# A change to a kernel

A Trainium2 kernel in Tile for eight cores. Each change is traced through the code before it is run; then its result is given, and at the end why.

## The inputs

From the reference program:

~~~python
kernel_name = 'mk_seq_preln_d1_jaxref_r4_ec1551'
~~~

The reference program's inputs, by name, type and shape, before any split over the cores:

~~~text
L0_attn_x: bfloat16 [2, 4096, 256]
L0_attn_time_mix_k: bfloat16 [256]
L0_attn_time_mix_v: bfloat16 [256]
L0_attn_time_mix_r: bfloat16 [256]
L0_attn_W_k: bfloat16 [256, 256]
L0_attn_W_v: bfloat16 [256, 256]
L0_attn_W_r: bfloat16 [256, 256]
L0_attn_W_o: bfloat16 [256, 256]
L0_attn_time_decay: bfloat16 [256]
L0_attn_time_first: bfloat16 [256]
L0_ffn_w1_w: bfloat16 [1024, 256]
L0_ffn_w1_s: bfloat16 [1024]
L0_ffn_w2_w: bfloat16 [1024, 256]
L0_ffn_w2_s: bfloat16 [1024]
L0_ffn_h1_w: bfloat16 [1024, 1024]
L0_ffn_h1_s: bfloat16 [1024]
L0_ffn_h2_w: bfloat16 [1024, 1024]
L0_ffn_h2_s: bfloat16 [1024]
L0_ffn_w3_w: bfloat16 [256, 1024]
L0_ffn_w3_s: bfloat16 [256]
~~~

## The kernel

This version passes the check below.

~~~python
import numpy as np
import ml_dtypes
import concourse.bass as bass
from concourse import mybir
F32 = mybir.dt.float32
BF16 = mybir.dt.bfloat16
ACT = mybir.ActivationFunctionType
ALU = mybir.AluOpType
AX = mybir.AxisListType
T = 1024
HALF = 512
GROUPS = [(0, 128), (128, 256), (256, 1024)]
FB = [(0, 128), (128, 256), (256, 512), (512, 768), (768, 1024)]
NEG = -1.0e30
EM30 = float(np.exp(-30.0))
LN_EPS = 1e-5
PFX = "L0_attn_"
FFX = "L0_ffn_"
def input_shard_spec():
    return {"L0_attn_x": ("core_a", None, None)}
def _tables():
    rows = []
    for pid in range(8):
        b, j = pid // 4, pid % 4
        cnt, bias, ok = [], [], []
        for r in range(8):
            for h in range(2):
                end = (r % 4) * T + (h + 1) * HALF
                good = r // 4 == b and end <= j * T
                cnt.append(float(j * T - end) if good else 0.0)
                bias.append(0.0 if good else NEG)
                ok.append(1.0 if good else 0.0)
        rows.append([0.0 if j == 0 else 1.0, 0.0, 0.0, 0.0] + cnt + bias + ok)
    return np.array(rows, dtype=np.float32)
def kernel(tc, ins, outs):
    nc = tc.nc
    x_in = ins["L0_attn_x"]
    out = outs[0]
    groups = [list(range(8))]
    tab_np = _tables()
    ntab = tab_np.shape[1]
    tab_d = nc.inline_tensor(tab_np, name="ranktab")
    rev = np.zeros((2, HALF), dtype=np.float32)
    tt = HALF - 1 - np.arange(HALF)
    rev[0], rev[1] = tt % 256, tt - tt % 256
    rev_d = nc.inline_tensor(rev.astype(ml_dtypes.bfloat16), name="revtab")
    idb_d = nc.inline_tensor(np.eye(128, dtype=np.float32).astype(ml_dtypes.bfloat16), name="idb")
    idf_d = nc.inline_tensor(np.eye(128, dtype=np.float32), name="idf")
    pid = nc.scalar.partition_id()
    j = nc.scalar.snap(pid % 4)
    gpid = nc.gpsimd.partition_id()
    from contextlib import ExitStack
    with ExitStack() as es:
        P1 = es.enter_context(tc.sbuf_pool(name="persist", bufs=1))
        PW = es.enter_context(tc.sbuf_pool(name="work", bufs=2))
        PO = es.enter_context(tc.sbuf_pool(name="work1", bufs=1))
        PA = es.enter_context(tc.tile_pool(name="acc", bufs=4, space=bass.MemoryType.PSUM))
        PT = es.enter_context(tc.tile_pool(name="att", bufs=4, space=bass.MemoryType.PSUM))
        idb = P1.tile([128, 128], BF16, name="idb")
        idf = P1.tile([128, 128], F32, name="idf")
        xs = [P1.tile([128, 2, 256], BF16, name="xs%d" % q) for q in range(4)]
        xh = P1.tile([1, 256], BF16, name="xh")
        tab = P1.tile([128, ntab], F32, name="tab")
        revt = P1.tile([2, HALF], BF16, name="revt")
        wdec2 = P1.tile([2, 256], BF16, name="wdec2")
        vecA = P1.tile([10, 128], BF16, name="vecA")
        vecB = P1.tile([32, 128], BF16, name="vecB")
        s3b = P1.tile([128, 256], BF16, name="s3b")
        def x_tile(t):
            return xs[t // 2][:, t % 2, :]
        def wT(nm, rows, cols):
            t = P1.tile([128, cols // 128, rows], BF16, name="T_" + nm)
            nc.sync.dma_start_transpose(out=t[:], in_=ins[nm][:, :])
            return t
        nc.sync.dma_start(out=idb[:], in_=idb_d[:, :])
        WkT = wT(PFX + "W_k", 256, 256)
        WvT = wT(PFX + "W_v", 256, 256)
        for q in range(4):
            nc.scalar.dma_start(
                out=xs[q][:],
                in_=x_in[0, bass.ds(j * T + q * 256, 256), :].rearrange("(t p) d -> p t d", p=128),
            )
        nc.scalar.dma_start(out=xh[:], in_=x_in[0, bass.ds((j * T + 4095) % 4096, 1), :])
        namesA = [PFX + "time_mix_k", PFX + "time_mix_v", PFX + "time_mix_r", PFX + "time_decay", PFX + "time_first"]
        for q, nm in enumerate(namesA):
            (nc.gpsimd if q < 3 else nc.scalar).dma_start(out=vecA[2 * q:2 * q + 2, :], in_=ins[nm][:].rearrange("(c p) -> c p", p=128))
        nc.gpsimd.dma_start(out=wdec2[:], in_=ins[PFX + "time_decay"][:].unsqueeze(0).to_broadcast([2, 256]))
        nc.gpsimd.dma_start(out=revt[:], in_=rev_d[:, :])
        nc.gpsimd.dma_start(out=tab[:], in_=tab_d[bass.ds(gpid, 1), :].to_broadcast([128, ntab]))
        nc.gpsimd.dma_start(out=idf[:], in_=idf_d[:, :])
        WrT = wT(PFX + "W_r", 256, 256)
        WoT = wT(PFX + "W_o", 256, 256)
        namesB = [FFX + "w1_s", FFX + "w2_s", FFX + "h1_s", FFX + "h2_s"]
        for q, nm in enumerate(namesB):
            nc.gpsimd.dma_start(out=vecB[8 * q:8 * q + 8, :], in_=ins[nm][:].rearrange("(c p) -> c p", p=128))
        nc.gpsimd.dma_start(out=s3b[:], in_=ins[FFX + "w3_s"][:].unsqueeze(0).to_broadcast([128, 256]))
        w1T = wT(FFX + "w1_w", 1024, 256)
        w2T = wT(FFX + "w2_w", 1024, 256)
        mhalf = P1.tile([128, 8], F32, name="mhalf")
        nc.vector.memset(mhalf[:], -0.5)
        def layernorm(srcs, dsts, parts):
            nt = len(srcs)
            st = PW.tile([128, 2, 6], F32, name="st", tag="lnst")
            mv = PW.tile([128, 2, 2], F32, name="mv", tag="lnmv")
            ve = PW.tile([128, 2], F32, name="ve", tag="lnve")
            rs = PW.tile([128, 2], F32, name="rs", tag="lnrs")
            for t in range(nt):
                nc.vector.bn_stats(out=st[0:parts, t, :], in_=srcs[t])
                nc.vector.bn_aggr(out=mv[0:parts, t, :], in_=st[0:parts, t, :])
            nc.vector.tensor_scalar(out=ve[0:parts, 0:nt], in0=mv[0:parts, 0:nt, 1], scalar1=LN_EPS, scalar2=None, op0=ALU.add)
            nc.gpsimd.tensor_tensor(out=rs[0:parts, 0:nt], in0=ve[0:parts, 0:nt], in1=mhalf[0:parts, 0:nt], op=ALU.pow)
            for t in range(nt):
                nc.vector.tensor_scalar(out=dsts[t], in0=srcs[t], scalar1=mv[0:parts, t, 0:1], scalar2=rs[0:parts, t:t + 1],
                                        op0=ALU.subtract, op1=ALU.mult)
        xnT = [P1.tile([128, 2, HALF + 2], BF16, name="xnT%d" % i) for i in range(2)]
        def ln1(q):
            xn = PW.tile([128, 2, 256], BF16, name="xn", tag="xn")
            layernorm([xs[q][:, t, :] for t in range(2)], [xn[:, t, :] for t in range(2)], 128)
            ps = PT.tile([128, 2, 512], BF16, name="tps", tag="att")
            for t in range(2):
                for d in range(2):
                    nc.tensor.transpose(ps[:, d, t * 128:(t + 1) * 128], xn[:, t, d * 128:(d + 1) * 128], idb[:])
            h, o = q // 2, 1 + (q % 2) * 256
            (nc.scalar.copy if q % 2 else nc.vector.tensor_copy)(xnT[h][:, :, o:o + 256], ps[:, :, 0:256])
            if q == 1:
                nc.vector.tensor_copy(xnT[1][:, :, 0:1], ps[:, :, 255:256])
        V = P1.tile([128, 44], F32, name="V")
        omm = P1.tile([128, 8], F32, name="omm")
        c12 = P1.tile([128, 8], F32, name="c12")
        cgl = P1.tile([128, 8], F32, name="cgl")
        wdec = [V[:, 6 + pt:7 + pt] for pt in range(2)]
        mixw = {}
        def vectors_a():
            vps = PT.tile([128, 512], BF16, name="vps", tag="att")
            nc.tensor.transpose(vps[:, 0:10], vecA[:], idb[0:10, 0:10])
            nc.vector.tensor_copy(V[:, 0:10], vps[:, 0:10])
            nc.vector.tensor_scalar(out=omm[:, 0:6], in0=vps[:, 0:6], scalar1=-1.0, scalar2=1.0, op0=ALU.mult, op1=ALU.add)
            nc.vector.tensor_scalar(out=omm[:, 6:8], in0=vps[:, 8:10], scalar1=0.5, scalar2=None, op0=ALU.mult)
        def mix(q, nm, W):
            cur = P1.tile([128, 2, 256], BF16, name="cur_" + nm)
            prv = P1.tile([128, 2, 256], BF16, name="prv_" + nm)
            for d in range(2):
                nc.vector.tensor_scalar(out=cur[:, d, :], in0=W[:, d, :], scalar1=V[:, 2 * q + d:2 * q + d + 1], scalar2=None, op0=ALU.mult)
                nc.vector.tensor_scalar(out=prv[:, d, :], in0=W[:, d, :], scalar1=omm[:, 2 * q + d:2 * q + d + 1], scalar2=None, op0=ALU.mult)
            mixw[nm] = (cur, prv)
        def vectors_b():
            vps = PT.tile([128, 512], BF16, name="vpsb", tag="att")
            nc.tensor.transpose(vps[:, 0:32], vecB[:], idb[0:32, 0:32])
            nc.vector.tensor_copy(V[:, 10:42], vps[:, 0:32])
            nc.vector.tensor_scalar(out=c12[:], in0=V[:, 10:18], scalar1=0.5, scalar2=None, op0=ALU.mult)
            nc.vector.tensor_tensor(out=cgl[:], in0=c12[:], in1=V[:, 18:26], op=ALU.mult)
        def halo():
            xnh = P1.tile([1, 256], BF16, name="xnh")
            layernorm([xh[:]], [xnh[:]], 1)
            ps = PT.tile([128, 2, 512], BF16, name="hps", tag="att")
            for d in range(2):
                nc.tensor.transpose(ps[:, d, 0:1], xnh[:, d * 128:(d + 1) * 128], idb[0:1, 0:1])
            nc.vector.tensor_scalar(out=xnT[0][:, :, 0:1], in0=ps[:, :, 0:1], scalar1=tab[:, 0:1], scalar2=None, op0=ALU.mult)
        kS = P1.tile([128, 2, T], F32, name="kS")
        vS = P1.tile([128, 2, T], BF16, name="vS")
        rS = P1.tile([128, 2, T], BF16, name="rS")
        cat = P1.tile([128, 2, 4], F32, name="cat")
        def proj(h, nm, pt, decay=False):
            cur, prv = mixw[nm]
            ps = PT.tile([128, 512], F32, name="pr", tag="att")
            c = slice(pt * 128, (pt + 1) * 128)
            for d in range(2):
                nc.tensor.matmul(ps[:], lhsT=cur[:, d, c], rhs=xnT[h][:, d, 1:HALF + 1], start=d == 0, stop=False)
                nc.tensor.matmul(ps[:], lhsT=prv[:, d, c], rhs=xnT[h][:, d, 0:HALF], start=False, stop=(d == 1 and not decay))
            if decay:
                nc.tensor.matmul(ps[:], lhsT=wdec2[:, c], rhs=revt[:], start=False, stop=True)
            return ps
        def pre(h):
            nm = PW.tile([128, 2], F32, name="nm", tag="nm")
            s = slice(h * HALF, (h + 1) * HALF)
            for pt in range(2):
                kk = proj(h, "k", pt, decay=True)
                nc.vector.tensor_reduce(out=cat[:, h, pt:pt + 1], in_=kk[:], axis=AX.X, op=ALU.max)
                nc.vector.tensor_scalar(out=nm[:, pt:pt + 1], in0=cat[:, h, pt:pt + 1], scalar1=-1.0, scalar2=None, op0=ALU.mult)
                ex = PW.tile([128, 512], F32, name="ex", tag="ex")
                nc.scalar.activation(ex[:], kk[:], ACT.Exp, bias=nm[:, pt:pt + 1])
                vv = proj(h, "v", pt)
                nc.scalar.copy(vS[:, pt, s], vv[:])
                jk = PW.tile([128, 512], BF16, name="jk", tag="jk")
                nc.vector.scalar_tensor_tensor(out=jk[:], in0=ex[:], scalar=EM30, in1=vv[:],
                                               op0=ALU.max, op1=ALU.mult, accum_out=cat[:, h, 2 + pt:3 + pt])
        def pre2(h):
            s = slice(h * HALF, (h + 1) * HALF)
            for pt in range(2):
                kp = proj(h, "k", pt)
                nc.scalar.copy(kS[:, pt, s], kp[:])
            for pt in range(2):
                rp = proj(h, "r", pt)
                th = PW.tile([128, 512], F32, name="th", tag="ex")
                nc.scalar.activation(th[:], rp[:], ACT.Tanh, scale=0.5)
                nc.gpsimd.tensor_scalar(out=rS[:, pt, s], in0=th[:], scalar1=0.5, scalar2=0.5, op0=ALU.mult, op1=ALU.add)
        NS = 16
        B = P1.tile([128, 2, NS], F32, name="B")
        OK = P1.tile([128, 2, NS], F32, name="OK")
        ps0 = P1.tile([128, 2], F32, name="ps0")
        qs0 = P1.tile([128, 2], F32, name="qs0")
        def state_tables():
            for pt in range(2):
                nc.vector.scalar_tensor_tensor(out=B[:, pt, :], in0=tab[:, 4:4 + NS], scalar=wdec[pt],
                                               in1=tab[:, 4 + NS:4 + 2 * NS], op0=ALU.mult, op1=ALU.add)
                nc.gpsimd.tensor_copy(OK[:, pt, :], tab[:, 4 + 2 * NS:4 + 3 * NS])
        def exchange():
            tp = PT.tile([128, 512], F32, name="xps", tag="att")
            snd = P1.tile([8, 128], F32, name="snd")
            nc.tensor.transpose(tp[0:8, 0:128], cat[:].rearrange("p h s -> p (h s)"), idf[:])
            nc.vector.tensor_copy(snd[:], tp[0:8, 0:128])
            rcv = P1.tile([64, 128], F32, name="rcv")
            with tc.collective(replica_groups=groups, shared_outs=[rcv[:]], sems=1) as cc:
                (sem,) = cc.sems
                inc = cc.remote_dma_broadcast_einops(rcv[:], snd[:], remote_sem=sem, repeat="R p f -> S (R p) f")
                cc.wait_inc(sem, inc, acquire=[rcv[:]])
            bp = PT.tile([128, 512], F32, name="bps", tag="att")
            nc.tensor.transpose(bp[:, 0:64], rcv[:], idf[0:64, 0:64])
            st = bp[:, 0:64].rearrange("p (n s) -> p s n", s=4)
            W = PW.tile([128, 2, NS], F32, name="W", tag="cw")
            E = PW.tile([128, 2, NS], F32, name="E", tag="ce")
            nc.vector.tensor_tensor(out=W[:], in0=st[:, 0:2, :], in1=B[:], op=ALU.add)
            nc.vector.tensor_reduce(out=ps0[:], in_=W[:], axis=AX.X, op=ALU.max)
            nc.vector.tensor_tensor(out=W[:], in0=W[:], in1=ps0[:].unsqueeze(2).to_broadcast([128, 2, NS]), op=ALU.subtract)
            nc.scalar.activation(E[:], W[:], ACT.Exp)
            nc.vector.tensor_copy(Pt[:, :, 0], ps0[:])
            nc.vector.scalar_tensor_tensor(out=E[:], in0=E[:], scalar=EM30, in1=OK[:], op0=ALU.max, op1=ALU.mult)
            nc.vector.tensor_tensor(out=E[:], in0=E[:], in1=st[:, 2:4, :], op=ALU.mult)
            nc.vector.tensor_reduce(out=qs0[:], in_=E[:], axis=AX.X, op=ALU.add)
            nc.vector.tensor_copy(Q[:, :, 0], qs0[:])
        Pt = P1.tile([128, 2, T + 2], F32, name="Pt")
        Q = P1.tile([128, 2, T + 2], BF16, name="Q")
        x1 = P1.tile([128, 8, 256], F32, name="x1")
        xn2T = [P1.tile([128, 2, b - a], BF16, name="xn2T%d" % i) for i, (a, b) in enumerate(FB)]
        GA = [P1.tile([128, 2, 2, b - a], F32, name="GA%d" % i) for i, (a, b) in enumerate(GROUPS)]
        GT = [P1.tile([128, 2, b - a], F32, name="GT%d" % i) for i, (a, b) in enumerate(GROUPS)]
        def weights(g):
            a, b = GROUPS[g]
            n = b - a
            step = min(n, 256)
            for o in range(0, n, step):
                c, e = a + o, a + o + step
                for pt in range(2):
                    nc.vector.tensor_tensor_scan(out=Pt[:, pt, c + 1:e + 1], data0=wdec[pt].to_broadcast([128, step]), data1=kS[:, pt, c:e],
                                                 initial=ps0[:, pt:pt + 1] if c == 0 else Pt[:, pt, c:c + 1], op0=ALU.add, op1=ALU.max)
                for pt in range(2):
                    nc.vector.scalar_tensor_tensor(out=GA[g][:, 0, pt, o:o + step], in0=Pt[:, pt, c:e], scalar=wdec[pt],
                                                   in1=Pt[:, pt, c + 1:e + 1], op0=ALU.add, op1=ALU.subtract)
                nc.vector.tensor_tensor(out=GA[g][:, 1, :, o:o + step], in0=kS[:, :, c:e], in1=Pt[:, :, c + 1:e + 1], op=ALU.subtract)
                eng = nc.gpsimd if g == 2 else nc.vector
                eng.tensor_tensor(out=GT[g][:, :, o:o + step], in0=kS[:, :, c:e], in1=Pt[:, :, c:e], op=ALU.subtract)
            nc.scalar.activation(GA[g][:], GA[g][:], ACT.Exp)
            for pt in range(2):
                nc.scalar.activation(GT[g][:, pt, :], GT[g][:, pt, :], ACT.Tanh, bias=omm[:, 6 + pt:7 + pt], scale=0.5)
        def attend(i):
            a, b = FB[i]
            n = b - a
            g = [q for q, (ga, gb) in enumerate(GROUPS) if ga <= a < gb][0]
            o = a - GROUPS[g][0]
            A, C, TH = GA[g][:, 0, :, o:o + n], GA[g][:, 1, :, o:o + n], GT[g][:, :, o:o + n]
            nc.vector.tensor_scalar(out=A, in0=A, scalar1=EM30, scalar2=None, op0=ALU.max)
            nc.vector.scalar_tensor_tensor(out=C, in0=C, scalar=EM30, in1=vS[:, :, a:b], op0=ALU.max, op1=ALU.mult)
            for pt in range(2):
                nc.vector.tensor_tensor_scan(out=Q[:, pt, a + 1:b + 1], data0=A[:, pt, :], data1=C[:, pt, :],
                                             initial=qs0[:, pt:pt + 1] if a == 0 else Q[:, pt, a:a + 1], op0=ALU.mult, op1=ALU.add)
            SG = PW.tile([128, 2, 256], BF16, name="SG", tag="SG")
            S = PW.tile([128, 2, 256], BF16, name="S", tag="S")
            nc.vector.tensor_scalar(out=SG[:, :, 0:n], in0=TH, scalar1=0.5, scalar2=0.5, op0=ALU.mult, op1=ALU.add)
            nc.vector.tensor_tensor(out=S[:, :, 0:n], in0=vS[:, :, a:b], in1=Q[:, :, a:b], op=ALU.subtract)
            nc.vector.tensor_tensor(out=S[:, :, 0:n], in0=S[:, :, 0:n], in1=SG[:, :, 0:n], op=ALU.mult)
            nc.vector.tensor_tensor(out=S[:, :, 0:n], in0=S[:, :, 0:n], in1=Q[:, :, a:b], op=ALU.add)
            nc.vector.tensor_tensor(out=S[:, :, 0:n], in0=S[:, :, 0:n], in1=rS[:, :, a:b], op=ALU.mult)
            nt, t0 = n // 128, a // 128
            for t in range(nt):
                op = PT.tile([128, 512], F32, name="op", tag="att")
                for d in range(2):
                    nc.tensor.matmul(op[:, 0:256], lhsT=S[:, d, t * 128:(t + 1) * 128], rhs=WoT[:, d, :], start=d == 0, stop=d == 1)
                nc.vector.tensor_tensor(out=x1[:, t0 + t, :], in0=op[:, 0:256], in1=x_tile(t0 + t), op=ALU.add)
            xn = PW.tile([128, 2, 256], BF16, name="xn2", tag="xn")
            layernorm([x1[:, t0 + t, :] for t in range(nt)], [xn[:, t, :] for t in range(nt)], 128)
            tp = PT.tile([128, 2, 512], BF16, name="tps2", tag="att")
            for t in range(nt):
                for d in range(2):
                    nc.tensor.transpose(tp[:, d, t * 128:(t + 1) * 128], xn[:, t, d * 128:(d + 1) * 128], idb[:])
            nc.vector.tensor_copy(xn2T[i][:], tp[:, :, 0:n])
        hid = {}
        def gate(i):
            a, b = FB[i]
            n = b - a
            hA = PW.tile([128, 8, 256], BF16, name="hA", tag="hA")
            hid[i, 0] = hA
            for m in range(8):
                c = slice(m * 128, (m + 1) * 128)
                u = PA.tile([128, 512], F32, name="a", tag="acc")
                g = PA.tile([128, 512], F32, name="g", tag="acc")
                for d in range(2):
                    nc.tensor.matmul(u[:, 0:n], lhsT=w1T[:, d, c], rhs=xn2T[i][:, d, :], start=d == 0, stop=d == 1)
                for d in range(2):
                    nc.tensor.matmul(g[:, 0:n], lhsT=w2T[:, d, c], rhs=xn2T[i][:, d, :], start=d == 0, stop=d == 1)
                th = PW.tile([128, 256], F32, name="fth", tag="fth")
                nc.scalar.activation(th[:, 0:n], u[:, 0:n], ACT.Tanh, scale=c12[:, m:m + 1])
                nc.vector.scalar_tensor_tensor(out=th[:, 0:n], in0=th[:, 0:n], scalar=1.0, in1=u[:, 0:n], op0=ALU.add, op1=ALU.mult)
                nc.vector.scalar_tensor_tensor(out=hA[:, m, 0:n], in0=g[:, 0:n], scalar=cgl[:, m:m + 1], in1=th[:, 0:n], op0=ALU.mult, op1=ALU.mult)
        def hidden(i, lay):
            a, b = FB[i]
            n = b - a
            W, so = ((h1T, 26), (h2T, 34))[lay]
            src = hid[i, lay]
            dst = PW.tile([128, 8, 256], BF16, name="hB", tag="hB%d" % lay)
            hid[i, lay + 1] = dst
            for m in range(8):
                u = PA.tile([128, 512], F32, name="a2", tag="acc")
                for k in range(8):
                    nc.tensor.matmul(u[:, 0:n], lhsT=W[:, k, m * 128:(m + 1) * 128], rhs=src[:, k, 0:n], start=k == 0, stop=k == 7)
                nc.scalar.activation(dst[:, m, 0:n], u[:, 0:n], ACT.Gelu, scale=V[:, so + m:so + m + 1])
        def final(i):
            a, b = FB[i]
            nt, t0 = (b - a) // 128, a // 128
            src = hid[i, 2]
            osb = P1.tile([128, nt, 256], BF16, name="osb%d" % i)
            for t in range(nt):
                u = PA.tile([128, 512], F32, name="a3", tag="acc")
                for k in range(8):
                    nc.tensor.matmul(u[:, 0:256], lhsT=src[:, k, t * 128:(t + 1) * 128], rhs=w3s[:, k, :], start=k == 0, stop=k == 7)
                nc.vector.tensor_tensor(out=osb[:, t, :], in0=u[:, 0:256], in1=x1[:, t0 + t, :], op=ALU.add)
            rcv = P1.tile([128, 8, nt, 256], BF16, name="orcv%d" % i)
            with tc.collective(replica_groups=groups, shared_outs=[rcv[:]], sems=1) as cc:
                (sem,) = cc.sems
                inc = cc.remote_dma_broadcast_einops(rcv[:], osb[:], remote_sem=sem, repeat="R p t f -> S p R t f")
                cc.wait_inc(sem, inc, acquire=[rcv[:]])
            for q in range(2):
                for jj in range(4):
                    r0 = jj * T + a
                    (nc.sync if jj % 2 else nc.scalar).dma_start(
                        out=out[q, r0:r0 + b - a, :].rearrange("(t p) d -> p t d", p=128), in_=rcv[:, q * 4 + jj, :, :])
        ln1(0)
        halo()
        ln1(1)
        vectors_a()
        mix(0, "k", WkT)
        mix(1, "v", WvT)
        pre(0)
        ln1(2)
        ln1(3)
        pre(1)
        mix(2, "r", WrT)
        state_tables()
        exchange()
        pre2(0)
        h1T = wT(FFX + "h1_w", 1024, 1024)
        h2T = wT(FFX + "h2_w", 1024, 1024)
        w3T = wT(FFX + "w3_w", 256, 1024)
        w3s = w3T
        weights(0)
        vectors_b()
        attend(0)
        weights(1)
        pre2(1)
        gate(0)
        hidden(0, 0)
        attend(1)
        for k in range(8):
            nc.gpsimd.tensor_tensor(out=w3s[:, k, :], in0=w3T[:, k, :], in1=s3b[:], op=ALU.mult)
        hidden(0, 1)
        final(0)
        weights(2)
        for i in range(1, len(FB)):
            gate(i)
            hidden(i, 0)
            if i + 1 < len(FB):
                attend(i + 1)
            hidden(i, 1)
            final(i)
~~~

## The check

Each version is built for the chip and then run in the instruction-level simulator with its race detector on. The run must end, and the outputs must be finite and agree with the reference within bounds. A version can fail by a data race, a semaphore race, a deadlock, NaN or inf, wrong values, a read of memory that it has not written, or a refusal by the build. The simulator fills memory that was never written with NaN and refuses most reads of bytes that still belong to an earlier tile. Tile gives a tile its slot at its first write; tiles of one tag take their slots in the order in which the code first writes them, while other ready work may be reordered; a deadlock over slots is found when the kernel is built.

## Change 1, to the kernel above

~~~diff
--- before.py
+++ after.py
@@ -72,58 +72,80 @@
             t = P1.tile([128, cols // 128, rows], BF16, name="T_" + nm)
             nc.sync.dma_start_transpose(out=t[:], in_=ins[nm][:, :])
             return t
+        ENG = mybir.EngineType
         nc.sync.dma_start(out=idb[:], in_=idb_d[:, :])
         WkT = wT(PFX + "W_k", 256, 256)
         WvT = wT(PFX + "W_v", 256, 256)
-        for q in range(4):
+        WrT = wT(PFX + "W_r", 256, 256)
+        WoT = wT(PFX + "W_o", 256, 256)
+        w1T = wT(FFX + "w1_w", 1024, 256)
+        w2T = wT(FFX + "w2_w", 1024, 256)
+        def load_x(q):
             nc.scalar.dma_start(
                 out=xs[q][:],
                 in_=x_in[0, bass.ds(j * T + q * 256, 256), :].rearrange("(t p) d -> p t d", p=128),
             )
+        load_x(0)
         nc.scalar.dma_start(out=xh[:], in_=x_in[0, bass.ds((j * T + 4095) % 4096, 1), :])
-        namesA = [PFX + "time_mix_k", PFX + "time_mix_v", PFX + "time_mix_r", PFX + "time_decay", PFX + "time_first"]
-        for q, nm in enumerate(namesA):
-            (nc.gpsimd if q < 3 else nc.scalar).dma_start(out=vecA[2 * q:2 * q + 2, :], in_=ins[nm][:].rearrange("(c p) -> c p", p=128))
-        nc.gpsimd.dma_start(out=wdec2[:], in_=ins[PFX + "time_decay"][:].unsqueeze(0).to_broadcast([2, 256]))
-        nc.gpsimd.dma_start(out=revt[:], in_=rev_d[:, :])
-        nc.gpsimd.dma_start(out=tab[:], in_=tab_d[bass.ds(gpid, 1), :].to_broadcast([128, ntab]))
-        nc.gpsimd.dma_start(out=idf[:], in_=idf_d[:, :])
-        WrT = wT(PFX + "W_r", 256, 256)
-        WoT = wT(PFX + "W_o", 256, 256)
-        namesB = [FFX + "w1_s", FFX + "w2_s", FFX + "h1_s", FFX + "h2_s"]
-        for q, nm in enumerate(namesB):
-            nc.gpsimd.dma_start(out=vecB[8 * q:8 * q + 8, :], in_=ins[nm][:].rearrange("(c p) -> c p", p=128))
-        nc.gpsimd.dma_start(out=s3b[:], in_=ins[FFX + "w3_s"][:].unsqueeze(0).to_broadcast([128, 256]))
-        w1T = wT(FFX + "w1_w", 1024, 256)
-        w2T = wT(FFX + "w2_w", 1024, 256)
+        for q in range(1, 4):
+            load_x(q)
         mhalf = P1.tile([128, 8], F32, name="mhalf")
+        zero = P1.tile([128, 256], BF16, name="zero")
+        nc.vector.memset(zero[:], 0.0)
         nc.vector.memset(mhalf[:], -0.5)
-        def layernorm(srcs, dsts, parts):
+        def loads_a():
+            namesA = [PFX + "time_mix_k", PFX + "time_mix_v", PFX + "time_mix_r", PFX + "time_decay", PFX + "time_first"]
+            for q, nm in enumerate(namesA):
+                nc.gpsimd.dma_start(out=vecA[2 * q:2 * q + 2, :], in_=ins[nm][:].rearrange("(c p) -> c p", p=128))
+            nc.gpsimd.dma_start(out=wdec2[:], in_=ins[PFX + "time_decay"][:].unsqueeze(0).to_broadcast([2, 256]))
+            nc.gpsimd.dma_start(out=revt[:], in_=rev_d[:, :])
+            nc.gpsimd.dma_start(out=tab[:], in_=tab_d[bass.ds(gpid, 1), :].to_broadcast([128, ntab]))
+        def loads_b():
+            nc.gpsimd.dma_start(out=idf[:], in_=idf_d[:, :])
+            namesB = [FFX + "w1_s", FFX + "w2_s", FFX + "h1_s", FFX + "h2_s"]
+            for q, nm in enumerate(namesB):
+                nc.gpsimd.dma_start(out=vecB[8 * q:8 * q + 8, :], in_=ins[nm][:].rearrange("(c p) -> c p", p=128))
+            nc.gpsimd.dma_start(out=s3b[:], in_=ins[FFX + "w3_s"][:].unsqueeze(0).to_broadcast([128, 256]))
+        def warm(k):
+            for _ in range(2 * k):
+                wp = PT.tile([128, 512], F32, name="wp", tag="att")
+                nc.tensor.matmul(wp[:, 0:256], lhsT=zero[:, 0:128], rhs=zero[:], start=True, stop=True)
+        def ln_stats(srcs, parts):
             nt = len(srcs)
-            st = PW.tile([128, 2, 6], F32, name="st", tag="lnst")
-            mv = PW.tile([128, 2, 2], F32, name="mv", tag="lnmv")
-            ve = PW.tile([128, 2], F32, name="ve", tag="lnve")
-            rs = PW.tile([128, 2], F32, name="rs", tag="lnrs")
+            st = PW.tile([128, 2, 6], F32, name="st", tag="lnst", bufs=4)
+            mv = PW.tile([128, 2, 2], F32, name="mv", tag="lnmv", bufs=4)
+            ve = PW.tile([128, 2], F32, name="ve", tag="lnve", bufs=4)
+            rs = PW.tile([128, 2], F32, name="rs", tag="lnrs", bufs=4)
             for t in range(nt):
                 nc.vector.bn_stats(out=st[0:parts, t, :], in_=srcs[t])
+            for t in range(nt):
                 nc.vector.bn_aggr(out=mv[0:parts, t, :], in_=st[0:parts, t, :])
             nc.vector.tensor_scalar(out=ve[0:parts, 0:nt], in0=mv[0:parts, 0:nt, 1], scalar1=LN_EPS, scalar2=None, op0=ALU.add)
             nc.gpsimd.tensor_tensor(out=rs[0:parts, 0:nt], in0=ve[0:parts, 0:nt], in1=mhalf[0:parts, 0:nt], op=ALU.pow)
-            for t in range(nt):
+            return mv, rs
+        def ln_apply(srcs, dsts, parts, stats):
+            mv, rs = stats
+            for t in range(len(srcs)):
                 nc.vector.tensor_scalar(out=dsts[t], in0=srcs[t], scalar1=mv[0:parts, t, 0:1], scalar2=rs[0:parts, t:t + 1],
                                         op0=ALU.subtract, op1=ALU.mult)
         xnT = [P1.tile([128, 2, HALF + 2], BF16, name="xnT%d" % i) for i in range(2)]
-        def ln1(q):
-            xn = PW.tile([128, 2, 256], BF16, name="xn", tag="xn")
-            layernorm([xs[q][:, t, :] for t in range(2)], [xn[:, t, :] for t in range(2)], 128)
+        def ln1_srcs(q):
+            return [xs[q][:, t, :] for t in range(2)]
+        xn1 = {}
+        def ln1_apply(q, stats):
+            xn1[q] = PW.tile([128, 2, 256], BF16, name="xn", tag="xn")
+            ln_apply(ln1_srcs(q), [xn1[q][:, t, :] for t in range(2)], 128, stats)
+        def ln1_flip(q):
             ps = PT.tile([128, 2, 512], BF16, name="tps", tag="att")
             for t in range(2):
                 for d in range(2):
-                    nc.tensor.transpose(ps[:, d, t * 128:(t + 1) * 128], xn[:, t, d * 128:(d + 1) * 128], idb[:])
+                    nc.tensor.transpose(ps[:, d, t * 128:(t + 1) * 128], xn1[q][:, t, d * 128:(d + 1) * 128], idb[:])
+            return ps
+        def ln1_out(q, ps, copy):
             h, o = q // 2, 1 + (q % 2) * 256
-            (nc.scalar.copy if q % 2 else nc.vector.tensor_copy)(xnT[h][:, :, o:o + 256], ps[:, :, 0:256])
+            copy(xnT[h][:, :, o:o + 256], ps[:, :, 0:256])
             if q == 1:
-                nc.vector.tensor_copy(xnT[1][:, :, 0:1], ps[:, :, 255:256])
+                nc.gpsimd.tensor_copy(xnT[1][:, :, 0:1], xnT[0][:, :, HALF:HALF + 1])
         V = P1.tile([128, 44], F32, name="V")
         omm = P1.tile([128, 8], F32, name="omm")
         c12 = P1.tile([128, 8], F32, name="c12")
@@ -136,12 +158,16 @@
             nc.vector.tensor_copy(V[:, 0:10], vps[:, 0:10])
             nc.vector.tensor_scalar(out=omm[:, 0:6], in0=vps[:, 0:6], scalar1=-1.0, scalar2=1.0, op0=ALU.mult, op1=ALU.add)
             nc.vector.tensor_scalar(out=omm[:, 6:8], in0=vps[:, 8:10], scalar1=0.5, scalar2=None, op0=ALU.mult)
-        def mix(q, nm, W):
+        def mix(q, nm, W, eng):
             cur = P1.tile([128, 2, 256], BF16, name="cur_" + nm)
             prv = P1.tile([128, 2, 256], BF16, name="prv_" + nm)
             for d in range(2):
-                nc.vector.tensor_scalar(out=cur[:, d, :], in0=W[:, d, :], scalar1=V[:, 2 * q + d:2 * q + d + 1], scalar2=None, op0=ALU.mult)
-                nc.vector.tensor_scalar(out=prv[:, d, :], in0=W[:, d, :], scalar1=omm[:, 2 * q + d:2 * q + d + 1], scalar2=None, op0=ALU.mult)
+                for dst, sc in ((cur, V), (prv, omm)):
+                    c = sc[:, 2 * q + d:2 * q + d + 1]
+                    if eng is nc.scalar:
+                        nc.scalar.activation(dst[:, d, :], W[:, d, :], ACT.Copy, scale=c)
+                    else:
+                        eng.tensor_scalar(out=dst[:, d, :], in0=W[:, d, :], scalar1=c, scalar2=None, op0=ALU.mult)
             mixw[nm] = (cur, prv)
         def vectors_b():
             vps = PT.tile([128, 512], BF16, name="vpsb", tag="att")
@@ -149,9 +175,8 @@
             nc.vector.tensor_copy(V[:, 10:42], vps[:, 0:32])
             nc.vector.tensor_scalar(out=c12[:], in0=V[:, 10:18], scalar1=0.5, scalar2=None, op0=ALU.mult)
             nc.vector.tensor_tensor(out=cgl[:], in0=c12[:], in1=V[:, 18:26], op=ALU.mult)
-        def halo():
-            xnh = P1.tile([1, 256], BF16, name="xnh")
-            layernorm([xh[:]], [xnh[:]], 1)
+        xnh = P1.tile([1, 256], BF16, name="xnh")
+        def halo_out():
             ps = PT.tile([128, 2, 512], BF16, name="hps", tag="att")
             for d in range(2):
                 nc.tensor.transpose(ps[:, d, 0:1], xnh[:, d * 128:(d + 1) * 128], idb[0:1, 0:1])
@@ -162,7 +187,7 @@
         cat = P1.tile([128, 2, 4], F32, name="cat")
         def proj(h, nm, pt, decay=False):
             cur, prv = mixw[nm]
-            ps = PT.tile([128, 512], F32, name="pr", tag="att")
+            ps = PA.tile([128, 512], F32, name="pr", tag="acc")
             c = slice(pt * 128, (pt + 1) * 128)
             for d in range(2):
                 nc.tensor.matmul(ps[:], lhsT=cur[:, d, c], rhs=xnT[h][:, d, 1:HALF + 1], start=d == 0, stop=False)
@@ -170,30 +195,29 @@
             if decay:
                 nc.tensor.matmul(ps[:], lhsT=wdec2[:, c], rhs=revt[:], start=False, stop=True)
             return ps
-        def pre(h):
-            nm = PW.tile([128, 2], F32, name="nm", tag="nm")
-            s = slice(h * HALF, (h + 1) * HALF)
-            for pt in range(2):
-                kk = proj(h, "k", pt, decay=True)
-                nc.vector.tensor_reduce(out=cat[:, h, pt:pt + 1], in_=kk[:], axis=AX.X, op=ALU.max)
-                nc.vector.tensor_scalar(out=nm[:, pt:pt + 1], in0=cat[:, h, pt:pt + 1], scalar1=-1.0, scalar2=None, op0=ALU.mult)
-                ex = PW.tile([128, 512], F32, name="ex", tag="ex")
-                nc.scalar.activation(ex[:], kk[:], ACT.Exp, bias=nm[:, pt:pt + 1])
-                vv = proj(h, "v", pt)
-                nc.scalar.copy(vS[:, pt, s], vv[:])
-                jk = PW.tile([128, 512], BF16, name="jk", tag="jk")
-                nc.vector.scalar_tensor_tensor(out=jk[:], in0=ex[:], scalar=EM30, in1=vv[:],
-                                               op0=ALU.max, op1=ALU.mult, accum_out=cat[:, h, 2 + pt:3 + pt])
-        def pre2(h):
-            s = slice(h * HALF, (h + 1) * HALF)
-            for pt in range(2):
-                kp = proj(h, "k", pt)
-                nc.scalar.copy(kS[:, pt, s], kp[:])
-            for pt in range(2):
-                rp = proj(h, "r", pt)
-                th = PW.tile([128, 512], F32, name="th", tag="ex")
-                nc.scalar.activation(th[:], rp[:], ACT.Tanh, scale=0.5)
-                nc.gpsimd.tensor_scalar(out=rS[:, pt, s], in0=th[:], scalar1=0.5, scalar2=0.5, op0=ALU.mult, op1=ALU.add)
+        def pre_k(h, pt):
+            nm = PW.tile([128, 1], F32, name="nm", tag="nm", bufs=4)
+            kk = proj(h, "k", pt, decay=True)
+            nc.vector.tensor_reduce(out=cat[:, h, pt:pt + 1], in_=kk[:], axis=AX.X, op=ALU.max)
+            nc.vector.tensor_scalar(out=nm[:], in0=cat[:, h, pt:pt + 1], scalar1=-1.0, scalar2=None, op0=ALU.mult)
+            ex = PW.tile([128, 512], F32, name="ex", tag="ex")
+            nc.scalar.activation(ex[:], kk[:], ACT.Exp, bias=nm[:])
+            return ex
+        def pre_v(h, pt):
+            return proj(h, "v", pt)
+        def pre_q(h, pt, ex, vv):
+            jk = PW.tile([128, 512], BF16, name="jk", tag="jk", bufs=1)
+            nc.vector.scalar_tensor_tensor(out=jk[:], in0=ex[:], scalar=EM30, in1=vv[:],
+                                           op0=ALU.max, op1=ALU.mult, accum_out=cat[:, h, 2 + pt:3 + pt])
+            nc.scalar.copy(vS[:, pt, h * HALF:(h + 1) * HALF], vv[:])
+        def keys(h, pt):
+            kp = proj(h, "k", pt)
+            nc.scalar.copy(kS[:, pt, h * HALF:(h + 1) * HALF], kp[:])
+        def gates(h, pt):
+            rp = proj(h, "r", pt)
+            th = PW.tile([128, 512], F32, name="th", tag="ex")
+            nc.scalar.activation(th[:], rp[:], ACT.Tanh, scale=0.5)
+            nc.gpsimd.tensor_scalar(out=rS[:, pt, h * HALF:(h + 1) * HALF], in0=th[:], scalar1=0.5, scalar2=0.5, op0=ALU.mult, op1=ALU.add)
         NS = 16
         B = P1.tile([128, 2, NS], F32, name="B")
         OK = P1.tile([128, 2, NS], F32, name="OK")
@@ -204,16 +228,17 @@
                 nc.vector.scalar_tensor_tensor(out=B[:, pt, :], in0=tab[:, 4:4 + NS], scalar=wdec[pt],
                                                in1=tab[:, 4 + NS:4 + 2 * NS], op0=ALU.mult, op1=ALU.add)
                 nc.gpsimd.tensor_copy(OK[:, pt, :], tab[:, 4 + 2 * NS:4 + 3 * NS])
+        rcv = P1.tile([64, 128], F32, name="rcv")
         def exchange():
             tp = PT.tile([128, 512], F32, name="xps", tag="att")
             snd = P1.tile([8, 128], F32, name="snd")
             nc.tensor.transpose(tp[0:8, 0:128], cat[:].rearrange("p h s -> p (h s)"), idf[:])
             nc.vector.tensor_copy(snd[:], tp[0:8, 0:128])
-            rcv = P1.tile([64, 128], F32, name="rcv")
             with tc.collective(replica_groups=groups, shared_outs=[rcv[:]], sems=1) as cc:
                 (sem,) = cc.sems
                 inc = cc.remote_dma_broadcast_einops(rcv[:], snd[:], remote_sem=sem, repeat="R p f -> S (R p) f")
                 cc.wait_inc(sem, inc, acquire=[rcv[:]])
+        def compose():
             bp = PT.tile([128, 512], F32, name="bps", tag="att")
             nc.tensor.transpose(bp[:, 0:64], rcv[:], idf[0:64, 0:64])
             st = bp[:, 0:64].rearrange("p (n s) -> p s n", s=4)
@@ -224,6 +249,8 @@
             nc.vector.tensor_tensor(out=W[:], in0=W[:], in1=ps0[:].unsqueeze(2).to_broadcast([128, 2, NS]), op=ALU.subtract)
             nc.scalar.activation(E[:], W[:], ACT.Exp)
             nc.vector.tensor_copy(Pt[:, :, 0], ps0[:])
+            return st, E
+        def compose_q(st, E):
             nc.vector.scalar_tensor_tensor(out=E[:], in0=E[:], scalar=EM30, in1=OK[:], op0=ALU.max, op1=ALU.mult)
             nc.vector.tensor_tensor(out=E[:], in0=E[:], in1=st[:, 2:4, :], op=ALU.mult)
             nc.vector.tensor_reduce(out=qs0[:], in_=E[:], axis=AX.X, op=ALU.add)
@@ -234,7 +261,7 @@
         xn2T = [P1.tile([128, 2, b - a], BF16, name="xn2T%d" % i) for i, (a, b) in enumerate(FB)]
         GA = [P1.tile([128, 2, 2, b - a], F32, name="GA%d" % i) for i, (a, b) in enumerate(GROUPS)]
         GT = [P1.tile([128, 2, b - a], F32, name="GT%d" % i) for i, (a, b) in enumerate(GROUPS)]
-        def weights(g):
+        def weights(g, meanwhile=None):
             a, b = GROUPS[g]
             n = b - a
             step = min(n, 256)
@@ -250,6 +277,8 @@
                 eng = nc.gpsimd if g == 2 else nc.vector
                 eng.tensor_tensor(out=GT[g][:, :, o:o + step], in0=kS[:, :, c:e], in1=Pt[:, :, c:e], op=ALU.subtract)
             nc.scalar.activation(GA[g][:], GA[g][:], ACT.Exp)
+            if meanwhile:
+                meanwhile()
             for pt in range(2):
                 nc.scalar.activation(GT[g][:, pt, :], GT[g][:, pt, :], ACT.Tanh, bias=omm[:, 6 + pt:7 + pt], scale=0.5)
         def attend(i):
@@ -260,11 +289,11 @@
             A, C, TH = GA[g][:, 0, :, o:o + n], GA[g][:, 1, :, o:o + n], GT[g][:, :, o:o + n]
             nc.vector.tensor_scalar(out=A, in0=A, scalar1=EM30, scalar2=None, op0=ALU.max)
             nc.vector.scalar_tensor_tensor(out=C, in0=C, scalar=EM30, in1=vS[:, :, a:b], op0=ALU.max, op1=ALU.mult)
+            SG = PW.tile([128, 2, 256], BF16, name="SG", tag="SG")
+            S = PW.tile([128, 2, 256], BF16, name="S", tag="S")
             for pt in range(2):
                 nc.vector.tensor_tensor_scan(out=Q[:, pt, a + 1:b + 1], data0=A[:, pt, :], data1=C[:, pt, :],
                                              initial=qs0[:, pt:pt + 1] if a == 0 else Q[:, pt, a:a + 1], op0=ALU.mult, op1=ALU.add)
-            SG = PW.tile([128, 2, 256], BF16, name="SG", tag="SG")
-            S = PW.tile([128, 2, 256], BF16, name="S", tag="S")
             nc.vector.tensor_scalar(out=SG[:, :, 0:n], in0=TH, scalar1=0.5, scalar2=0.5, op0=ALU.mult, op1=ALU.add)
             nc.vector.tensor_tensor(out=S[:, :, 0:n], in0=vS[:, :, a:b], in1=Q[:, :, a:b], op=ALU.subtract)
             nc.vector.tensor_tensor(out=S[:, :, 0:n], in0=S[:, :, 0:n], in1=SG[:, :, 0:n], op=ALU.mult)
@@ -277,7 +306,8 @@
                     nc.tensor.matmul(op[:, 0:256], lhsT=S[:, d, t * 128:(t + 1) * 128], rhs=WoT[:, d, :], start=d == 0, stop=d == 1)
                 nc.vector.tensor_tensor(out=x1[:, t0 + t, :], in0=op[:, 0:256], in1=x_tile(t0 + t), op=ALU.add)
             xn = PW.tile([128, 2, 256], BF16, name="xn2", tag="xn")
-            layernorm([x1[:, t0 + t, :] for t in range(nt)], [xn[:, t, :] for t in range(nt)], 128)
+            rows = [x1[:, t0 + t, :] for t in range(nt)]
+            ln_apply(rows, [xn[:, t, :] for t in range(nt)], 128, ln_stats(rows, 128))
             tp = PT.tile([128, 2, 512], BF16, name="tps2", tag="att")
             for t in range(nt):
                 for d in range(2):
@@ -313,7 +343,8 @@
                 for k in range(8):
                     nc.tensor.matmul(u[:, 0:n], lhsT=W[:, k, m * 128:(m + 1) * 128], rhs=src[:, k, 0:n], start=k == 0, stop=k == 7)
                 nc.scalar.activation(dst[:, m, 0:n], u[:, 0:n], ACT.Gelu, scale=V[:, so + m:so + m + 1])
-        def final(i):
+        rcvs = [P1.tile([128, 8, (b - a) // 128, 256], BF16, name="orcv%d" % i) for i, (a, b) in enumerate(FB)]
+        def final(i, cc):
             a, b = FB[i]
             nt, t0 = (b - a) // 128, a // 128
             src = hid[i, 2]
@@ -323,51 +354,88 @@
                 for k in range(8):
                     nc.tensor.matmul(u[:, 0:256], lhsT=src[:, k, t * 128:(t + 1) * 128], rhs=w3s[:, k, :], start=k == 0, stop=k == 7)
                 nc.vector.tensor_tensor(out=osb[:, t, :], in0=u[:, 0:256], in1=x1[:, t0 + t, :], op=ALU.add)
-            rcv = P1.tile([128, 8, nt, 256], BF16, name="orcv%d" % i)
-            with tc.collective(replica_groups=groups, shared_outs=[rcv[:]], sems=1) as cc:
-                (sem,) = cc.sems
-                inc = cc.remote_dma_broadcast_einops(rcv[:], osb[:], remote_sem=sem, repeat="R p t f -> S p R t f")
-                cc.wait_inc(sem, inc, acquire=[rcv[:]])
+            rcv = rcvs[i]
+            inc = cc.remote_dma_broadcast_einops(rcv[:], osb[:], remote_sem=cc.sems[i], repeat="R p t f -> S p R t f")
+            cc.wait_inc(cc.sems[i], inc, acquire=[rcv[:]])
             for q in range(2):
                 for jj in range(4):
                     r0 = jj * T + a
-                    (nc.sync if jj % 2 else nc.scalar).dma_start(
-                        out=out[q, r0:r0 + b - a, :].rearrange("(t p) d -> p t d", p=128), in_=rcv[:, q * 4 + jj, :, :])
-        ln1(0)
-        halo()
-        ln1(1)
-        vectors_a()
-        mix(0, "k", WkT)
-        mix(1, "v", WvT)
-        pre(0)
-        ln1(2)
-        ln1(3)
-        pre(1)
-        mix(2, "r", WrT)
-        state_tables()
-        exchange()
-        pre2(0)
+                    eng = (nc.sync, nc.scalar)[jj % 2 if i == len(FB) - 1 else 0]
+                    eng.dma_start(out=out[q, r0:r0 + b - a, :].rearrange("(t p) d -> p t d", p=128), in_=rcv[:, q * 4 + jj, :, :])
+        with tc.manual_schedule(engines={ENG.PE, ENG.Activation, ENG.DVE, ENG.Pool}):
+            loads_a()
+            warm(12)
+            s0 = ln_stats(ln1_srcs(0), 128)
+            sh = ln_stats([xh[:]], 1)
+            s1 = ln_stats(ln1_srcs(1), 128)
+            vectors_a()
+            warm(6)
+            ln1_apply(0, s0)
+            ln_apply([xh[:]], [xnh[:]], 1, sh)
+            p0 = ln1_flip(0)
+            mix(1, "v", WvT, nc.scalar)
+            mix(0, "k", WkT, nc.vector)
+            warm(4)
+            halo_out()
+            ln1_apply(1, s1)
+            ln1_out(0, p0, nc.vector.tensor_copy)
+            p1 = ln1_flip(1)
+            warm(2)
+            s2 = ln_stats(ln1_srcs(2), 128)
+            ln1_out(1, p1, nc.scalar.copy)
+            e00 = pre_k(0, 0)
+            ln1_apply(2, s2)
+            v00 = pre_v(0, 0)
+            p2 = ln1_flip(2)
+            s3 = ln_stats(ln1_srcs(3), 128)
+            loads_b()
+            e01 = pre_k(0, 1)
+            ln1_out(2, p2, nc.scalar.copy)
+            pre_q(0, 0, e00, v00)
+            ln1_apply(3, s3)
+            p3 = ln1_flip(3)
+            v01 = pre_v(0, 1)
+            ln1_out(3, p3, nc.vector.tensor_copy)
+            pre_q(0, 1, e01, v01)
+            state_tables()
+            mix(2, "r", WrT, nc.gpsimd)
+            e10 = pre_k(1, 0)
+            v10 = pre_v(1, 0)
+            e11 = pre_k(1, 1)
+            pre_q(1, 0, e10, v10)
+            v11 = pre_v(1, 1)
+            pre_q(1, 1, e11, v11)
+            exchange()
+            keys(0, 0)
+            keys(0, 1)
+            gates(0, 0)
+            vectors_b()
+            st, E = compose()
+            weights(0, lambda: compose_q(st, E))
+            gates(0, 1)
+            keys(1, 0)
+            keys(1, 1)
+            attend(0)
+            gates(1, 0)
+            gates(1, 1)
         h1T = wT(FFX + "h1_w", 1024, 1024)
         h2T = wT(FFX + "h2_w", 1024, 1024)
         w3T = wT(FFX + "w3_w", 256, 1024)
         w3s = w3T
-        weights(0)
-        vectors_b()
-        attend(0)
         weights(1)
-        pre2(1)
         gate(0)
         hidden(0, 0)
         attend(1)
         for k in range(8):
             nc.gpsimd.tensor_tensor(out=w3s[:, k, :], in0=w3T[:, k, :], in1=s3b[:], op=ALU.mult)
         hidden(0, 1)
-        final(0)
-        weights(2)
-        for i in range(1, len(FB)):
-            gate(i)
-            hidden(i, 0)
-            if i + 1 < len(FB):
-                attend(i + 1)
-            hidden(i, 1)
-            final(i)
+        with tc.collective(replica_groups=groups, shared_outs=[r[:] for r in rcvs], sems=len(FB)) as cc:
+            final(0, cc)
+            weights(2)
+            for i in range(1, len(FB)):
+                gate(i)
+                hidden(i, 0)
+                if i + 1 < len(FB):
+                    attend(i + 1)
+                hidden(i, 1)
+                final(i, cc)
~~~

### Trace

1. Inventory, in diff order.
- Loads: `WrT`, `WoT`, `w1T`, `w2T` transposes move up the sync queue. `load_x` is split around `xh`. `zero` [128,256] bf16 is added. `loads_a`/`loads_b` become functions, all on gpsimd.
- `warm`: dummy matmuls into tag `att`.
- `layernorm` becomes `ln_stats`/`ln_apply`; its four tags get bufs=4.
- `ln1` becomes apply, flip and out. The column-0 copy of `xnT[1]` moves to gpsimd and reads `xnT[0]`.
- `mix` takes an engine. `halo` splits, with `xnh` hoisted.
- `proj` moves from `att` to `acc`. `pre`/`pre2` split into `pre_k`, `pre_v`, `pre_q`, `keys`, `gates`; `nm` gets bufs=4 and `jk` bufs=1.
- `exchange`/`compose`/`compose_q`, with `rcv` hoisted; `weights` gains `meanwhile`; `SG`/`S` tile() calls move.
- `final` uses one outer collective with five semaphores and prebuilt `rcvs`.
- The first phase sits in `tc.manual_schedule` for PE, Activation, DVE and Pool.

2. Load order: does any reader precede its writer? `vecA`, `wdec2`, `revt`, `tab` are written in `loads_a()`, the first call of the block. `vectors_a` (vecA), `halo_out` (tab) and `pre_k` (wdec2, revt) come later. `idf`, `vecB`, `s3b` come from `loads_b()`, before `exchange` (idf), `vectors_b` (vecB) and the w3s product (s3b). `idb` is loaded on sync at the top. `zero` and `mhalf` are memset before the block. Each reader has its writer earlier.

3. `warm`: lhsT `zero[:, 0:128]`, rhs [128,256], output `wp[:, 0:256]` fp32, 1 KiB in one bank, start and stop both set. The operands are bf16 SBUF and the destination is PSUM, so it is legal. `wp` is read by nobody, so its release depends only on its matmul.

4. Fixed order makes slot cycles possible, so tag `att` (4 slots) is run by hand. `warm(12)`: 24 tiles, each freed by its matmul. `vps`: freed by the vector reads in `vectors_a`. `warm(6)`: 12 tiles. `p0 = ln1_flip(0)` stays live until `ln1_out(0, p0, ...)`. Meanwhile `warm(4)` takes 8 tiles and `halo_out` takes `hps`. Does one of the 8 need p0's slot? Under strict rotation the fourth would, and p0's reader stands behind it through hps and the DVE order: a cycle. Under slots taken from a free pool, p0 holds one and the other three circulate. Tile allocates from the free pool, so eight tiles pass through three slots.
Then p1 is live across `warm(2)` (4 tiles, three free slots) until `ln1_out(1, ...)`. p2 is freed at `ln1_out(2)`, p3 at `ln1_out(3)`. `xps` and `vpsb` are freed by their copies. `bp` (through `st`) stays live until `compose_q`, with no `att` allocation between. `attend(0)` then takes `op` and `tps2`. At no point are more than two long-lived tiles held.

5. Tag `acc` (4 slots), in write order: k00, v00, k01, v01, k10, v10, k11, v11, then keys and gates. k10 needs one freed: k00's reduce and Exp come earlier, and v00's readers in `pre_q(0, 0, ...)` too. At v10, `pre_q(0,1)` has also been issued. k11 has k01 and v01 released; v11 comes after `pre_q(1,0)`. In the block's order, the live set at k11 is v10 and k11. Every release precedes its need.

6. SBUF rotating tags. `ex` (2): e00, e01, e10 after `pre_q(0,0)`, e11 after `pre_q(0,1)`; `gates(0,0)` after both later `pre_q` calls. Each `th` is freed by the gpsimd tensor_scalar in the same call. `jk` (1) is written only by DVE and read by none. `lnst` group (4): s0, sh, s1, s2, then s3 needs s0 gone, and `ln1_apply(0, s0)` is earlier. `xn` (2): xn(2) needs xn(0), freed by flip(0); xn(3) needs xn(1), freed by flip(1). `nm` has four tiles for four calls. No cycle.

7. Cross-engine order inside the block: a single program order over the four engines is a total order, so local data dependencies cannot form a cycle if each value is produced earlier. `xnT[0]` columns 0, 1..256 and 257..512 are written by halo, out(0) and out(1), all before `pre_k(0,0)`, which reads 0..512. `xnT[1]` column 0 comes from `xnT[0][:, :, HALF:HALF + 1]`, column 512, token 511; formerly `ps[..255]` of quarter 1, the same token. Both operands are SBUF, as the Trainium skill's rule that GPSIMD cannot touch PSUM requires. `pre_k(1,0)` follows out(2) and out(3).

8. Mix: `V` and `omm` come from `vectors_a` before both mixes. `activation(..., ACT.Copy, scale=c)` uses a [128,1] fp32 pointer scale. The Trainium skill's ScalarE page gives scale as an immediate or a per-partition pointer operand, and default bias 0 adds nothing. "r" on gpsimd has SBUF operands only and precedes the first `gates`. The values are unchanged.

9. `pre_q` has DVE and ACT both reading `vv`'s bank. Could that collide? They are on different engines, and Tile serialises same-bank pairs within a tensor. The order fixed in the block is DVE then ACT, so nothing reverses.

10. Composition: `weights(0)` reads `kS[..., 0:128]`, written by keys(0,0) and keys(0,1), and `ps0` from `compose`. `compose_q` runs within weights(0): it needs E (the ACT Exp issued in `compose`), `OK`, and `st`. It writes `qs0` and `Q[:, :, 0]` before `attend(0)` reads them. `rS[..., 0:128]` for both pt comes from gates(0,0) and gates(0,1), before `attend(0)`. `weights(2)` at 512..1023 needs keys(1,*), which are done. `attend(3)` and `attend(4)` need gates(1,*), also done. `c12`, `cgl` are set before `gate(0)`.

11. Exchange: before it no engine waits on a peer; after it Pool's next work is `gates(0,0)`. All cores run the same order, so every core reaches its send. The hoisted `rcv` has the same shape and `compose` reads it after `acquire=[rcv[:]]`.

12. The wide collective: could one round's increments meet another's wait? `cc.sems[i]` for i=0..4 is a separate semaphore per round, each waited on once with its own `inc`. Each `rcvs[i]` has its own name and bytes, so round i+1 cannot overwrite data that round i's output DMAs read. Those DMAs follow `cc.wait_inc(..., acquire=[rcv[:]])`. `osb%d` is likewise unique. A wait on round i needs only peers' round-i sends, which depend on earlier rounds alone, so there is no cross-core cycle. Whether the builder accepts compute inside the scope is not visible in the printed lines.

13. Transposes against remote writes: the transposes of h1, h2 and w3 stand after `exchange` and before the second scope, as before, and no transpose is inside it. Tile serialises transposes against remote-DMA sends. The moved early ones precede all sends.

14. Space: `rcvs` total 8·8·256·2 = 32 KiB, equal to the earlier five tiles. `zero` adds 512 bytes, the extra ln and nm slots a few hundred, and dropping one `jk` saves 1,024. Growth is about nil. PSUM stays 4+4 banks.

15. Weighing: no certain fault is met. The riskiest new access is p0 held across `warm(4)`, closed by free-pool allocation and by the single-write release of `wp`. Next comes the long collective, closed by `remote_sem=cc.sems[i]` with distinct `rcvs[i]`. The forecast is a pass, with a slot deadlock the likeliest alternative.

Verdict before the run: it passes the check (chance of passing: 77 in 100).

### Result

The version passed the check.

## Why change 1 passed

A near version deadlocked:

~~~text
concourse.bass_interp.DeadlockException: Deadlock detected!
Tile mv_260 (needed by I-265, InstBNStatsAggregate from kernel.py::122) is waiting for a slot of tag 'lnmv' of pool 'work' (bufs=2); all of that tag's slots are held by mv_242, mv_252.
If the tiles on a line above must be live at the same time, raise bufs= for their tag or give some of them another tag.
Core 0, ins I-266, InstBNStatsAggregate from kernel.py::122 deadlocked waiting for instruction I-265, InstBNStatsAggregate from kernel.py::122 to start in instruction I-266
[cut]
~~~

From that version to this one:

~~~diff
--- before.py
+++ after.py
@@ -113,8 +113,8 @@
         def ln_stats(srcs, parts):
             nt = len(srcs)
-            st = PW.tile([128, 2, 6], F32, name="st", tag="lnst")
-            mv = PW.tile([128, 2, 2], F32, name="mv", tag="lnmv")
-            ve = PW.tile([128, 2], F32, name="ve", tag="lnve")
-            rs = PW.tile([128, 2], F32, name="rs", tag="lnrs")
+            st = PW.tile([128, 2, 6], F32, name="st", tag="lnst", bufs=4)
+            mv = PW.tile([128, 2, 2], F32, name="mv", tag="lnmv", bufs=4)
+            ve = PW.tile([128, 2], F32, name="ve", tag="lnve", bufs=4)
+            rs = PW.tile([128, 2], F32, name="rs", tag="lnrs", bufs=4)
             for t in range(nt):
                 nc.vector.bn_stats(out=st[0:parts, t, :], in_=srcs[t])
@@ -197,5 +197,5 @@
             return ps
         def pre_k(h, pt):
-            nm = PW.tile([128, 1], F32, name="nm", tag="nm")
+            nm = PW.tile([128, 1], F32, name="nm", tag="nm", bufs=4)
             kk = proj(h, "k", pt, decay=True)
             nc.vector.tensor_reduce(out=cat[:, h, pt:pt + 1], in_=kk[:], axis=AX.X, op=ALU.max)
@@ -207,5 +207,5 @@
             return proj(h, "v", pt)
         def pre_q(h, pt, ex, vv):
-            jk = PW.tile([128, 512], BF16, name="jk", tag="jk")
+            jk = PW.tile([128, 512], BF16, name="jk", tag="jk", bufs=1)
             nc.vector.scalar_tensor_tensor(out=jk[:], in0=ex[:], scalar=EM30, in1=vv[:],
                                            op0=ALU.max, op1=ALU.mult, accum_out=cat[:, h, 2 + pt:3 + pt])
~~~

The place most likely to break is the LayerNorm split under `tc.manual_schedule`. DVE is told to run `s0`, `sh` and `s1` before any apply: `ln1_apply(0, s0)` comes only after `s1 = ln_stats(ln1_srcs(1), 128)`. The `mv` and `rs` tiles of a call live until its `ln_apply` reads them, so three of each are live together. `bufs=4` on `lnmv` and `lnrs` holds three; later `s2` starts only after `ln1_apply(1, s1)`.

The near version left these tags at the pool's `bufs=2`. Its message says mv_260, needed by the aggregate I-265, waits for a slot of `lnmv` held by mv_242 and mv_252. By the order of the block those are the tiles of `s0` and `sh`, and mv_260 is that of `s1`, the only call that meets two holders whose applies are still to come. Their release is the apply that DVE may run only after I-265: a cycle. The deciding rule is from the message: when all slots of its tag are held, a tile waits until a holder is released.

`lnst` and `lnve` are freed inside each call. The `nm` and `jk` edits do not bear on it. In the earlier kernel `layernorm` computed and applied in one call, and no fixed schedule bound the engines.

On a chip. No chip run of this version is shown, and a pass in the simulator leaves that open.

The trace in hindsight. The forecast was right. Step 6 decided it, by counting the `lnst` group at four slots, though it did not say that `s0`, `sh` and `s1` are live at once, and step 15 ranked `p0` across `warm(4)` as riskier.

Two false steps. Step 1: the four weight transposes do not "move up the sync queue". They move up in the code, but the order of sync's loads in it, `idb`, `WkT`, `WvT`, `WrT`, `WoT`, `w1T`, `w2T`, is the same before and after; nothing in the verdict rests on it. Step 12: sends "depend on earlier rounds alone". Each send reads `osb`, built from `hid` and `x1`; no `rcvs` buffer feeds it, so no send takes data from an earlier round. Its conclusion, no cross-core cycle, stands.

Step 12 left builder acceptance of compute inside the scope open, and step 4 rested on free-pool allocation. The pass settles both for this build.

To carry over. When a change fixes engine order and moves a tile's last reader behind later first writes of the same tag, count the tiles live at once in that order against the tag's `bufs`.
